# A change to a kernel

A Trainium2 kernel in raw Bass. Each change is traced through the code before it is run; then its result is given, and at the end why.

## The inputs

From the reference program:

~~~python
kernel_name = 'mk_gnn_ffn_d1_gnn_r32_28a0b5'
~~~

The reference program's inputs, by name, type and shape:

~~~text
x: float32 [50000, 256]
src: int32 [50000]
dst: int32 [50000]
L0_gnn_W1_l: float32 [256, 256]
L0_gnn_b1: float32 [256]
L0_gnn_W1_r: float32 [256, 256]
L0_gnn_W2_l: float32 [256, 256]
L0_gnn_b2: float32 [256]
L0_gnn_W2_r: float32 [256, 256]
L0_ffn_attention_mask: float32 [8, 1, 1, 128]
L0_ffn_wr: float32 [256, 1]
L0_ffn_br: float32 [1]
L0_ffn_w1: float32 [256, 1024]
L0_ffn_b1: float32 [1024]
L0_ffn_w2: float32 [1024, 256]
L0_ffn_b2: float32 [256]
~~~

## The kernel

This version passes the check below. Parts that the changes do not touch are left out, as marked.

~~~python
import concourse.bass as bass
from concourse import mybir
from contextlib import ExitStack
def gnn_ffn_kernel(nc, x, src, dst, W1_l, b1, W1_r, W2_l, b2, W2_r, wr, br, F1, fb1, F2, fb2, out):
    fp32, f32r = mybir.dt.float32, mybir.dt.float32r
    i32, u32 = mybir.dt.int32, mybir.dt.uint32
    ALU, ACT, AX = mybir.AluOpType, mybir.ActivationFunctionType, mybir.AxisListType
    ds = bass.ds
    N, D = x.shape
    E = dst.shape[0]
    H = F1.shape[1]
    P = 128
    KD, KH = D // P, H // P
    R, TN = 125, 4
    GN = R * TN
    NG = N // GN
    NE, TE, EC = 100, 5, P
    NT = N // NE
    NC = N // R
    EPS = 1e-5
    KSEL = N // 2 - 1
    EB = E // R
    OCT = 8
    MAIN_TURNS = -(-KSEL // (R * TN)) - 3
    MAIN = MAIN_TURNS * TN
    MAIN_OCTS = -(-MAIN // OCT)
    REST_PAIR = (MAIN_TURNS - 3) // 2
    assert MAIN_TURNS % 2 == 1 and REST_PAIR == MAIN_OCTS - 2
    REST_OCTS = -(-(KSEL // NC + 1) * (NC - MAIN) // (R * OCT))
    OVER_OCTS = 6
    OVER = OVER_OCTS * OCT
    OVER_MAX = -(-(NC - MAIN) // OVER)
    FAR = 1.0e6
    HALF_BITS = 16
    DIGITS = HALF_BITS // 2
    rec = nc.dram_tensor("edge_records", [2 * E + 2 * EC, 4], fp32).ap()
    h_dram = nc.dram_tensor("hidden", [N, D], fp32).ap()
    rest_dram = nc.dram_tensor("rest_rows", [(REST_OCTS + 1) * OCT * R, 2], i32).ap()
    stat_dram = nc.dram_tensor("row_stats", [N, 4], fp32).ap()
    ctx = ExitStack()
    with ctx:
        def sb(name, shape, dt=fp32):
            return ctx.enter_context(nc.sbuf_tensor("sb_" + name, shape, dt))
        def sems(prefix, names):
            return {n: ctx.enter_context(nc.semaphore(prefix + n)) for n in names.split()}
        ident_w, ones = sb("ident", [P, P + 2]), sb("ones", [P, P])
        ident = ident_w[:, 1:P + 1]
        ones_r = sb("ones_r", [P, P], f32r)
        iota_n, tile_base = sb("iota_n", [P, GN]), sb("tile_base", [P, NT])
# ... lines 50 to 71 left out
        stat = sb("stat", [R, NC, 4])
        X4, G4 = sb("X", [P, 4, TN, D]), sb("G", [P, 4, TE, D])
        X, XN, G, GB = X4[:, 0:2], X4[:, 2:4], G4[:, 0:2], G4[:, 2:4]
        O = sb("O", [R, 2, TN, D])
        S = sb("S", [P, 2, TE, NE])
        idx = sb("idx", [P, 4, TE], u32)
        edge_at = sb("edge_at", [P, 2, TE])
        ST, MV = sb("ST", [P, 2, TN + TE, 6]), sb("MV", [P, 2, TN + TE, 2])
        RT, RR, RP, NMR = (sb(n, [P, 2, TN + TE]) for n in ("RT", "RR", "RP", "NMR"))
        own_shift = sb("own_shift", [R, 2, TN])
        wdot = sb("wdot", [R, 2, TN])
        U = sb("U", [P, 4 * 2 * KD * GN], f32r)
        part = 2 * KD * GN
        XTH, XTL, ATH, ATL = (U[:, n * part:(n + 1) * part].rearrange("p (s k n) -> p s k n", s=2, k=KD)
                              for n in range(4))
        HTH, HTL = (U[:, n * KH * GN:(n + 1) * KH * GN].rearrange("p (h n) -> p h n", h=KH) for n in range(2))
        CTH, CTL = sb("CTH", [P, KD, GN], f32r), sb("CTL", [P, KD, GN], f32r)
        GL = sb("GL", [P, 2, GN])
        BG, X2, YO, BB = X[0:R], XN[0:R], G[0:R, :, 0:TN, :], O
        SG = sb("SG", [R, 2, TN, 4])
# ... lines 92 to 110 left out
        CH_MAX = -(-E // EC)
# ... lines 112 to 119 left out
        WIDE = NC + 1
        def wides(t, n, dt=fp32):
            flat = t[0:R].rearrange("p s k d -> p (s k d)")
            return [flat[:, i * WIDE:i * WIDE + NC] for i in range(n)]
# ... lines 124 to 127 left out
        banks = [ctx.enter_context(nc.psum_tensor(f"ps_{i}", [P, 512], fp32)) for i in range(8)]
        q = sems("q_", "again w1r dst_in src_in turned pool_const bias_ld w_ld w_hi w_lo ends carries "
                       "rest_set rest_out fix_ok fix_ga place listed blk_last_ok blk_idx row_in lo_done lo_row rec_done rec_out dve_step waited")
        a = sems("a_", "x0 x1 x2 x3 rec0 rec1 rec2 rec3 st0 st1 ga0 ga1 ga2 ga3 idx stats aggr sqrt rstd nmr nme xn gn S T A D hi lo h")
        fix_names = "done free rec idx in step aggr sqrt op sums rows row_step row_aggr row_sqrt row_in T lo D res st landed"
        fa, fb = sems("fa_", fix_names), sems("fb_", fix_names)
        b = sems("b_", "h0 h1 x0 x1 ga0 ga1 st0 st1 idx S Sw T A D hi lo x1s stats aggr sqrt rstd nmr dot prod tab base")
        c = sems("c_", "step counted total cand octs over8 over rest_in stat_done stat_out max8 tab8 idx sidx g0 g1 sc0 sc1 "
                       "x2 T hiT loT h1 gelu hhi hlo m2a m2b y")
        ctx.enter_context(nc.allow_non_contiguous_dma(reason="a few columns of the set-up"))
        block = ctx.enter_context(nc.Block())
        def rows_of(t, g):
            return t.rearrange("(g k p) d -> g p k d", k=TN, p=R)[ds(g, 1)].rearrange("g p k d -> (g p) k d")
        SPREAD = 16 * (R // 16)
        def load_rows(eng, tile, rows, done):
            eng.dma_start(tile[0:SPREAD], rows[0:SPREAD]).then_inc(done, 16)
            eng.dma_start(tile[SPREAD:R], rows[SPREAD:R]).then_inc(done, 16)
        def store_rows(eng, rows, tile, done):
            eng.dma_start(rows[0:SPREAD], tile[0:SPREAD]).then_inc(done, 16)
            eng.dma_start(rows[SPREAD:R], tile[SPREAD:R]).then_inc(done, 16)
        def operand(e, n):
            own = (n < KD) == (e is b)
            return own, n % KD, n % KD + (0 if own else KD)
# ... lines 151 to 157 left out
        def _(sp):
# ... lines 159 to 169 left out
            def load_x(g, s4, first):
                if not first:
                    sp.wait_ge(a["T"], KD * (g - 3))
                load_rows(sp, X4[0:R, s4], rows_of(x, g), a[f"x{s4}"])
            def load_records(g, s4):
                _, starts = nc.values_load_multi_w_load_instructions(lo_row[0:1, ds(TE * g, TE)], engines=[mybir.EngineType.SP],
                                                                     min_val=0, max_val=E)
                for j, start in enumerate(starts):
                    sp.dma_start(edge_tab[:, ds(TE * g + j, 1), :].rearrange("p a w -> p (a w)"),
                                 rec[ds(start, EC), :]).then_inc(a[f"rec{s4}"], 16)
            def store_h(g, s):
                sp.wait_ge(a["h"], g + 1)
                store_rows(sp, rows_of(h_dram, g), O[:, s], a[f"st{s}"])
# ... lines 183 to 185 left out
            def next_records(g, s4):
                sp.wait_ge(a["idx"], g + 1)
                load_records(g + 4, s4)
# ... lines 189 to 216 left out
            def repair(f, second):
                if second:
                    num = sp.value_load(fix_num[0:1, 0:1], min_val=0, max_val=NG)
                else:
                    num = num_a
                with sp.If(num > 0):
                    if not second:
                        for s in range(2):
                            sp.wait_ge(b[f"x{s}"], 32)
                            sp.wait_ge(b[f"h{s}"], 32)
                    with sp.Fori(0, num) as k:
                        g = sp.value_load(fix_list[0:1, ds(k, 1)], min_val=0, max_val=NG - 1)
                        start = sp.value_load(fix_start[0:1, ds(g, 1)], min_val=0, max_val=E)
                        chunks = sp.value_load(fix_chunks[0:1, ds(g, 1)], min_val=1, max_val=CH_MAX)
                        before = sp.value_load(fix_before[0:1, ds(g, 1)], min_val=0, max_val=NG * CH_MAX)
                        sp.dma_start(X[0:R, 0], rows_of(x, g)).then_inc(f["rows"], 16)
                        sp.dma_start(XN[0:R, 0], rows_of(h_dram if second else x, g)).then_inc(f["rows"], 16)
                        with sp.Fori(0, chunks) as j:
                            sp.wait_ge(f["free"], before + j + 1)
                            sp.dma_start(fix_rec[:, :], rec[ds(start + EC * j, EC), :]).then_inc(f["rec"], 16)
                        sp.wait_ge(f["res"], k + 1)
                        sp.dma_start(rows_of(out if second else h_dram, g), O[:, 0]).then_inc(f["st"], 16)
                        sp.wait_ge(f["st"], 16 * k + 16)
                        sp.sem_inc(f["landed"], 1)
                    if not second:
                        for g in range(2):
                            load_rows(sp, X[0:R, g], rows_of(x, g), q["again"])
                            load_rows(sp, XN[0:R, g], rows_of(h_dram, g), q["again"])
                        sp.wait_ge(q["again"], 4 * 32)
                sp.sem_inc(f["done"], 1)
            repair(fa, False)
            def load_h(g, s, first):
                if not first:
                    sp.wait_ge(b["T"], 2 * g - 2)
                load_rows(sp, XN[0:R, s], rows_of(h_dram, g), b[f"h{s}"])
            def load_xb(g, s, first):
                if not first:
                    sp.wait_ge(b["base"], g - 1)
                    sp.wait_ge(b["dot"], g - 1)
                load_rows(sp, X[0:R, s], rows_of(x, g), b[f"x{s}"])
            def store_base(g, s):
                sp.wait_ge(b["base"], g + 1)
                store_rows(sp, rows_of(out, g), O[:, s], b[f"st{s}"])
# ... lines 260 to 292 left out
        def _(pool):
            gp = nc.gpsimd
            def wait_apart(done, count):
                pool.wait_ge(done, count)
                gp.tensor_tensor(pool_scrap[:, :], ones[0:1, 0:1], ones[0:1, 0:1], ALU.mult)
            def iota(t, pattern, base, mult):
                return gp.iota(t, pattern, base=base, channel_multiplier=mult, allow_small_or_imprecise_dtypes=True)
# ... lines 300 to 304 left out
            gp.affine_select(out=tri[:, :], in_=tri[:, :], compare_op=ALU.is_gt, fill=0.0, base=0,
                             pattern=[[1, R]], channel_multiplier=-1)
            gp.memset(ones[:, :], 1.0)
            iota(thr[:, :], [[NE, TN]], 0, NE * TN)
            iota(iota_n[:, :], [[1, GN]], 0, 0)
# ... lines 310 to 325 left out
            def fetch(out_t, table, offsets, done):
                for j in range(offsets.shape[1]):
                    gp.indirect_dma_start(out=out_t[:, j], out_offset=None, in_=table,
                                          in_offset=bass.IndirectOffsetOnAxis(ap=offsets[:, j:j + 1], axis=0),
                                          bounds_check=N - 1, oob_is_err=False).then_inc(done, 16)
            def edge_sources(g, s, done):
                gp.tensor_copy(idx[:, s, :], edge_tab[:, ds(TE * g, TE), 0].bitcast(i32)).then_inc(done, 1)
                wait_apart(done, g + 1)
            def gather_x(g, s4, turn, first):
                pool.wait_ge(a[f"rec{s4}"], 16 * TE * (turn + 1))
                if not first:
                    pool.wait_ge(a["A"], KD * (g - 3))
                edge_sources(g, s4, a["idx"])
                fetch(G4[:, s4], x, idx[:, s4], a[f"ga{s4}"])
# ... lines 340 to 346 left out
            def repair(f, second):
                pool.wait_ge(q["fix_ok"], 1)
                num = pool.value_load(fix_num[0:1, 0:1], min_val=0, max_val=NG)
                with pool.If(num > 0):
                    with pool.Fori(0, num) as k:
                        g = pool.value_load(fix_list[0:1, ds(k, 1)], min_val=0, max_val=NG - 1)
                        chunks = pool.value_load(fix_chunks[0:1, ds(g, 1)], min_val=1, max_val=CH_MAX)
                        before = pool.value_load(fix_before[0:1, ds(g, 1)], min_val=0, max_val=NG * CH_MAX)
                        with pool.Fori(0, chunks) as j:
                            pool.wait_ge(f["rec"], 16 * (before + j) + 16)
                            pool.sem_inc(q["waited"], 1)
                            gp.tensor_copy(idx[:, 0, 0:1], fix_rec[:, 0:1].bitcast(i32)).then_inc(f["idx"], 1)
                            pool.wait_ge(f["idx"], before + j + 1)
                            pool.sem_inc(q["waited"], 1)
                            fetch((GB if second else G)[:, 0], h_dram if second else x, idx[:, 0, 0:1], q["fix_ga"])
                            pool.wait_ge(q["fix_ga"], 16)
                            gp.inc_swdge_sem([q["fix_ga"]], [16], mode="sub")
                            pool.sem_inc(f["in"], 1)
                pool.wait_ge(f["done"], 1)
            for s in range(2):
                pool.wait_ge(a[f"ga{2 + s}"], 16 * TE * (NG // 4))
                edge_sources(s, 2 + s, b["idx"])
            repair(fa, False)
            for s in range(2):
                pool.wait_ge(a[f"st{s}"], 32 * (NG // 2))
            def gather_h(g, s, first):
                if not first:
                    pool.wait_ge(b["A"], 2 * g - 2)
                    edge_sources(g, 2 + s, b["idx"])
                fetch(GB[:, s], h_dram, idx[:, 2 + s], b[f"ga{s}"])
# ... lines 377 to 382 left out
            def fetch_selected(n, s, octs_made, first=False, rest=False):
                pool.wait_ge(c["rest_in" if rest else "tab8"], 32 * octs_made if rest else octs_made)
                if not first:
                    pool.wait_ge(c["x2"], n - 1)
                gp.tensor_copy(ig[:, s, :], n_tab[:, ds(TN * n, TN)])
                gp.tensor_copy(iq[:, s, :], q_tab[:, ds(TN * n, TN)]).then_inc(c["idx"], 1)
                wait_apart(c["idx"], n + 1)
                fetch(SG[:, s], stat_dram, iq[:, s], c[f"g{s}"])
                fetch(BG[:, s], out, ig[:, s], c[f"g{s}"])
            def store_selected(n, s):
                pool.wait_ge(c["y"], 2 * n + 2)
                gp.tensor_copy(isc[:, s, :], n_tab[:, ds(TN * n, TN)]).then_inc(c["sidx"], 1)
                wait_apart(c["sidx"], n + 1)
                for k in range(TN):
                    gp.indirect_dma_start(out=out, out_offset=bass.IndirectOffsetOnAxis(ap=isc[:, s, k:k + 1], axis=0),
                                          in_=YO[:, s, k, :], in_offset=None,
                                          bounds_check=N - 1, oob_is_err=False).then_inc(c[f"sc{s}"], 16)
            def list_over(columns):
                for k in columns:
                    gp.indirect_dma_start(out=rest_dram, out_offset=bass.IndirectOffsetOnAxis(ap=over_at[:, k:k + 1], axis=0),
                                          in_=over_rows[:, k, :], in_offset=None,
                                          bounds_check=(REST_OCTS + 1) * OCT * R - 1, oob_is_err=False).then_inc(c["over"], 16)
            def pair(i):
                fetch_selected(2 * i + 3, 1, i + 2)
                store_selected(2 * i, 0)
                fetch_selected(2 * i + 4, 0, i + 3)
                store_selected(2 * i + 1, 1)
# ... lines 410 to 439 left out
        def _(dve):
            v = nc.vector
            taken = {}
            def after(ins, on):
                taken[on.name] = taken.get(on.name, 0) + 1
                ins.then_inc(on, 1)
                dve.wait_ge(on, taken[on.name])
            def weight_low(n):
                _, _, at, hi, lo = weights[n]
                dve.wait_ge(q["w_hi"], n + 1)
                after(v.tensor_tensor(lo[:, :, :].rearrange(flat), at, hi[:, :, :].rearrange(flat).bitcast(fp32),
                                      ALU.subtract), q["w_lo"])
# ... lines 452 to 465 left out
            dve.wait_ge(q["pool_const"], 2)
            v.tensor_scalar(blk_diag[:, :], ident[0:R, 0:R], dst_f[:, EB - 1:EB], None, ALU.mult)
            after(v.tensor_scalar(blk_ends[:, :], dst_f[:, 0:EB:EB - 1], 1.0, None, ALU.add), q["blk_last_ok"])
            v.tensor_tensor(goes_on[:, 1:EB], dst_f[:, 1:EB], dst_f[:, 0:EB - 1], ALU.is_equal)
# ... lines 470 to 518 left out
            for k in range(TN):
                v.tensor_scalar(wgb[k], wg[k].bitcast(i32), thr[:, k:k + 1], 0.0, ALU.is_lt, ALU.add,
                                accum_out=blk_cnt[:, k:k + 1])
            after(v.tensor_copy(lane_cnt[:, :], ones[0:R, 0:1]), st)
            after(v.scalar_tensor_tensor(lo_f[:, :], blk_f[:, :], float(EB), blk_cnt[:, :], ALU.mult, ALU.add), q["lo_done"])
            dve.wait_ge(q["turned"], 5)
# ... lines 525 to 527 left out
            dve.wait_ge(q["bias_ld"], 16 * 6)
            v.tensor_copy(ones_r[:, :], ones[:, :])
            v.tensor_scalar(bias_r[:, :, :].rearrange("p n d -> p (n d)"), iota_n[:, 0:1].broadcast_to([P, 1 * D]), 0.0, None, ALU.mult)
            after(v.tensor_copy(bias_hi[:, :, :], bias_in[:, :, :]), st)
            after(v.tensor_tensor(bias_h[:, :, :], bias_in[:, :, :], bias_hi[:, :, :].bitcast(fp32), ALU.subtract), st)
            after(v.tensor_scalar(bias_h[:, :, :], bias_h[:, :, :], ident[0:2, 1:2], None, ALU.mult), st)
            after(v.scalar_tensor_tensor(bias_r[0:2, :, :], bias_hi[:, :, :].bitcast(fp32), ident[0:2, 0:1], bias_h[:, :, :],
                                         ALU.mult, ALU.add), st)
            flag, first, number, chunk_f, listed, until, key = (t[:, :] for t in grp)
# ... lines 537 to 539 left out
            v.tensor_tensor(tile_cnt[:, :], bound[:, 1:NT + 1], bound[:, 0:NT], ALU.subtract)
            v.tensor_tensor(number, bound[:, TE:NT + 1:TE], bound[:, 0:NT:TE], ALU.subtract)
            v.tensor_scalar(first, bound[:, 0:NT:TE], ordered[:, 0:1], None, ALU.mult)
            after(v.tensor_scalar(unordered[:, :], ordered[:, :], -1.0, 1.0, ALU.mult, ALU.add), st)
            v.tensor_reduce(listed, tile_cnt[:, :].rearrange("p (g k) -> p g k", k=TE), AX.X, ALU.max)
            v.tensor_copy(fix_start[:, :], first)
            after(v.tensor_scalar(all_edges[:, :], unordered[:, :], float(E), None, ALU.mult), st)
# ... lines 547 to 552 left out
            v.tensor_reduce(fix_sum[:, :], flag, AX.X, ALU.add)
            v.tensor_tensor_scan(key, ones[0:1, 0:NG], flag, 0.0, ALU.mult, ALU.add)
            after(v.tensor_tensor(listed, chunk_f, flag, ALU.mult), st)
            v.tensor_tensor_scan(until, ones[0:1, 0:NG], listed, 0.0, ALU.mult, ALU.add)
            after(v.tensor_tensor(place[:, :], key, flag, ALU.mult), q["place"])
            v.tensor_tensor(number, until, listed, ALU.subtract)
# ... lines 559 to 568 left out
            def low_parts(g, s, e, blocks):
                for n in blocks:
                    own, d, bank = operand(e, n)
                    hi, lo = (XTH, XTL) if own else (ATH, ATL)
                    dve.wait_ge(e["hi"], 2 * KD * g + n + 1)
                    v.tensor_tensor(lo[:, s, d, :], banks[bank][:, 0:GN], hi[:, s, d, :].bitcast(fp32),
                                    ALU.subtract).then_inc(e["lo"], 1)
            def edge_ends(g, s, e, first):
                if not first:
                    dve.wait_ge(e["A"], KD * (g - 1))
                v.scalar_tensor_tensor(S[:, s], iota_n[:, :].rearrange("p (j n) -> p j n", j=TE), tile_base[:, ds(TE * g, 1)],
                                       edge_tab[:, ds(TE * g, TE), 1:2].broadcast_to([P, TE, NE]),
                                       ALU.add, ALU.is_equal).then_inc(e["S"], 1)
            def stats_a(g, s4, turn):
                s = s4 % 2
                dve.wait_ge(a[f"x{s4}"], 32 * (turn + 1))
                for k in range(TN):
                    v.bn_stats(ST[0:R, s, k, :], X4[0:R, s4, k, :])
                dve.wait_ge(a[f"ga{s4}"], 16 * TE * (turn + 1))
                for j in range(TE):
                    last = v.bn_stats(ST[:, s, TN + j, :], G4[:, s4, j, :])
                last.then_inc(a["stats"], 1)
                dve.wait_ge(a["stats"], g + 1)
                v.memset(dve_scrap[:, :], 0.0)
                for k in range(TN + TE):
                    rows = R if k < TN else P
                    last = v.bn_aggr(MV[0:rows, s, k, :], ST[0:rows, s, k, :])
                last.then_inc(a["aggr"], 1)
            def rstd_a(g, s):
                dve.wait_ge(a["sqrt"], g + 1)
                v.reciprocal(RR[:, s, :], RT[:, s, :]).then_inc(a["rstd"], 1)
                dve.wait_ge(a["rstd"], g + 1)
                v.scalar_tensor_tensor(NMR[:, s, :], MV[:, s, :, 0], -1.0, RR[:, s, :], ALU.mult, ALU.mult).then_inc(a["nmr"], 1)
                number = edge_tab[:, ds(TE * g, TE), 2]
                v.tensor_tensor(RP[:, s, TN:], RR[:, s, TN:], number, ALU.mult)
                dve.wait_ge(a["nmr"], g + 1)
                v.tensor_scalar(own_shift[:, s, :], NMR[0:R, s, 0:TN], 1.0, None, ALU.add)
                v.tensor_tensor(NMR[:, s, TN:], NMR[:, s, TN:], number, ALU.mult).then_inc(a["nme"], 1)
            def turn_a(g, s, next_s4=None, next_turn=None, first=False, last=False):
                if not last:
                    edge_ends(g + 1, 1 - s, a, first)
                    rstd_a(g + 1, 1 - s)
                low_parts(g, s, a, range(2 * KD))
                if next_s4 is not None:
                    stats_a(g + 3, next_s4, next_turn)
# ... lines 614 to 629 left out
            def counted(on, base, per):
                n = [0]
                def step_(ins):
                    n[0] += 1
                    assert n[0] <= per
                    ins.then_inc(on, 1)
                    dve.wait_ge(on, base + n[0])
                    dve.sem_inc(q["waited"], 1)
                return step_, n
            def repair(f, second):
                CHUNK_STEPS, ROW_STEPS = (4 if second else 7), (21 if second else 14)
                dve.wait_ge(q["fix_ok"], 1)
                num = dve.value_load(fix_num[0:1, 0:1], min_val=0, max_val=NG)
                with dve.If(num > 0):
                    with dve.Fori(0, num) as k:
# ... lines 645 to 649 left out
                        with dve.Fori(0, chunks) as j:
# ... lines 651 to 653 left out
                            if not second:
# ... lines 655 to 658 left out
                                chunk(v.tensor_scalar(GB[:, 0, 0, :], G[:, 0, 0, :], MV[:, 0, 0, 0:1], RR[:, 0, 0:1],
                                                      ALU.subtract, ALU.mult))
                            chunk(v.tensor_tensor(edge_at[:, 0, 0:1], fix_rec[:, 1:2], tile_base[:, ds(TE * g, 1)], ALU.subtract))
                            v.tensor_scalar(S[:, 0].rearrange("p k n -> p (k n)"), iota_n[:, :], edge_at[:, 0, 0:1], None,
                                            ALU.is_equal).then_inc(f["op"], 1)
# ... lines 664 to 675 left out
                        dve.sem_inc(q["waited"], 1)
                        def stats(aggr_done, sqrt_done, count):
                            for m in range(TN):
                                last = v.bn_stats(ST[0:R, 0, m, :], X[0:R, 0, m, :])
                            step_(last)
                            for m in range(TN):
                                last = v.bn_aggr(MV[0:R, 0, m, :], ST[0:R, 0, m, :])
                            last.then_inc(aggr_done, 1)
                            dve.wait_ge(sqrt_done, count)
                            step_(v.reciprocal(RR[0:R, 0, 0:TN], RT[0:R, 0, 0:TN]))
                        if not second:
# ... lines 687 to 738 left out
            def dots(s):
                for k in range(TN):
                    last = v.scalar_tensor_tensor(G[0:R, s, k, :], X[0:R, s, k, :], MV[0:R, s, k, 0:1], wr_row[:, :],
                                                  ALU.subtract, ALU.mult, accum_out=wdot[:, s, k:k + 1])
                return last
            def router_rows(g, s, then):
                v.tensor_scalar(RP[0:R, s, 0:TN], RR[0:R, s, 0:TN], 1.0, None, ALU.add)
                v.scalar_tensor_tensor(NMR[0:R, s, 0:TN], MV[0:R, s, 0:TN, 0], -1.0, RR[0:R, s, 0:TN], ALU.mult, ALU.mult)
                then(dots(s))
                then(v.tensor_tensor(wdot[:, s, :], wdot[:, s, :], RR[0:R, s, 0:TN], ALU.mult))
                v.tensor_copy(stat[:, ds(TN * g, TN), 0], MV[0:R, s, 0:TN, 0])
                v.tensor_copy(stat[:, ds(TN * g, TN), 1], RR[0:R, s, 0:TN])
                then(v.tensor_scalar(stat[:, ds(TN * g, TN), 2], wdot[:, s, :], br_col[:, 0:1], None, ALU.add))
# ... lines 752 to 767 left out
            def turn_b(g, s, turn, first, last=False):
                low_parts(g, s, b, range(KD))
                if not first:
                    x1_b(g - 2, s, turn - 1)
                low_parts(g, s, b, range(KD, 2 * KD))
                if first:
                    edge_ends(g + 2, s, b, False)
                else:
                    router_b(g - 2, s, not last)
# ... lines 777 to 856 left out
            def next_eight(m):
                v.max(m8[:, :], key).then_inc(c["max8"], 1)
                dve.wait_ge(c["max8"], 2 * m + 1)
                v.tensor_scalar(m8far[:, :], m8[:, :], 0.0, FAR, ALU.is_equal, ALU.mult)
                v.match_replace(key, m8[:, :], key, 0.0).then_inc(c["max8"], 1)
                dve.wait_ge(c["max8"], 2 * m + 2)
                v.tensor_scalar(n_tab[:, ds(OCT * m, OCT)], m8[:, :], float(-R), lane[:, 0:1], ALU.mult, ALU.add)
                v.scalar_tensor_tensor(q_tab[:, ds(OCT * m, OCT)], m8far[:, :], lane[:, 1:2], m8[:, :], ALU.add,
                                       ALU.subtract).then_inc(c["tab8"], 1)
                dve.wait_ge(c["tab8"], m + 1)
# ... lines 867 to 879 left out
            def norm_c(n, s, turn, first):
                dve.wait_ge(c[f"g{s}"], 2 * 16 * TN * (turn + 1))
                if not first:
                    dve.wait_ge(c["T"], KD * (n - 1))
                for k in range(TN):
                    last = v.tensor_scalar(X2[:, s, k, :], BG[:, s, k, :], SG[:, s, k, 0:1], SG[:, s, k, 1:2],
                                           ALU.subtract, ALU.mult)
                v.tensor_copy(w_sel[:, s, :], SG[:, s, :, 2])
                for k in range(TN):
                    last = v.scalar_tensor_tensor(BB[:, s, k, :], fb2_row[:, :], SG[:, s, k, 2:3], BG[:, s, k, :], ALU.mult, ALU.add)
                last.then_inc(c["x2"], 1)
            def low_c(n):
                for d in range(KD):
                    dve.wait_ge(c["hiT"], KD * n + d + 1)
                    v.tensor_tensor(CTL[:, d, :], banks[d][:, 0:GN], CTH[:, d, :].bitcast(fp32), ALU.subtract).then_inc(c["loT"], 1)
            def hidden_c(n, first):
                for h in range(KH):
                    dve.wait_ge(c["gelu"], KH * n + h + 1)
                    if not first and h == 0:
                        dve.wait_ge(c["m2b"], n)
                    v.tensor_copy(HTH[:, h, :], GL[:, h % 2, :]).then_inc(c["hhi"], 1)
                    dve.wait_ge(c["hhi"], KH * n + h + 1)
                    v.tensor_tensor(HTL[:, h, :], GL[:, h % 2, :], HTH[:, h, :].bitcast(fp32), ALU.subtract).then_inc(c["hlo"], 1)
            def result_c(n, s, turn, first, m):
                dve.wait_ge(c["m2a" if m == 0 else "m2b"], n + 1)
                if m == 0:
                    dve.wait_ge(c["x2"], n + 1)
                if not first and m == 0:
                    dve.wait_ge(c[f"sc{s}"], 16 * TN * turn)
                for k in (2 * m, 2 * m + 1):
                    last = v.scalar_tensor_tensor(YO[:, s, k, :], banks[6 + m][0:R, (k % 2) * D:(k % 2) * D + D],
                                                  w_sel[:, s, k:k + 1], BB[:, s, k, :], ALU.mult, ALU.add)
                last.then_inc(c["y"], 1)
            def turn_c(n, s, turn, first, last=False):
                hidden_c(n, first and s == 0)
                if not last:
                    norm_c(n + 1, 1 - s, turn + s, first and s == 0)
                result_c(n, s, turn, first, 0)
                if not last:
                    low_c(n + 1)
                result_c(n, s, turn, first, 1)
# ... lines 921 to 959 left out
        def _(act):
            s_ = nc.scalar
            def high_parts(g, s, e, first, blocks):
                for n in blocks:
                    own, d, bank = operand(e, n)
                    act.wait_ge(e["T" if own else "A"], KD * g + d + 1)
                    if not first and n == 0:
                        act.wait_ge(e["D"], g - 1)
                    s_.activation((XTH if own else ATH)[:, s, d, :], banks[bank][:, 0:GN], ACT.Copy).then_inc(e["hi"], 1)
            def sqrt_a(g, s):
                act.wait_ge(a["aggr"], g + 1)
                s_.activation(RT[:, s, :], MV[:, s, :, 1], ACT.Sqrt, bias=eps_col[:, 0:1]).then_inc(a["sqrt"], 1)
            def norm_rows(g, s4):
                s = s4 % 2
                act.wait_ge(a["nme"], g + 1)
                for k in range(TN):
                    rows = X4[0:R, s4, k, :]
                    last = s_.activation(rows, rows, ACT.Identity, bias=own_shift[:, s, k:k + 1], scale=RR[0:R, s, k:k + 1])
                last.then_inc(a["xn"], 1)
            def norm_edges(g, s4):
                s = s4 % 2
                act.wait_ge(a["nme"], g + 1)
                for j in range(TE):
                    rows = G4[:, s4, j, :]
                    last = s_.activation(rows, rows, ACT.Identity, bias=NMR[:, s, TN + j:TN + j + 1],
                                         scale=RP[:, s, TN + j:TN + j + 1])
                last.then_inc(a["gn"], 1)
            def relu_a(g, s, turn, first):
                act.wait_ge(a["D"], g + 1)
                if not first:
                    act.wait_ge(a[f"st{s}"], 32 * turn)
                for m in range(TN // 2):
                    last = s_.activation(O[:, s, 2 * m:2 * m + 2, :].rearrange("p k d -> p (k d)"),
                                         banks[4 + 2 * s + m][0:R, :], ACT.Relu)
                last.then_inc(a["h"], 1)
            def load_weight(n):
                w, k, at, _, _ = weights[n]
                if n >= len(convs):
                    act.wait_ge(q["w_lo"], n)
                act.dma_start(at.rearrange("p (k n) -> p k n", k=k), w.rearrange("(k p) n -> p k n", p=P)).then_inc(q["w_ld"], 16)
            def weight_high(n):
                _, _, at, hi, _ = weights[n]
                act.wait_ge(q["w_ld"], 16 * max(n + 1, len(convs)))
                if n == convs.index("w1r"):
                    act.wait_ge(q["w1r"], 2)
                s_.activation(hi[:, :, :].rearrange(flat), at, ACT.Copy).then_inc(q["w_hi"], 1)
            for n in range(len(convs)):
                load_weight(n)
            for n in range(len(convs)):
                weight_high(n)
            sqrt_a(0, 0)
            norm_edges(0, 0)
            norm_rows(0, 0)
            sqrt_a(1, 1)
            def turn_a(g, s4, turn, stage, last=False):
                s = s4 % 2
                high_parts(g, s, a, stage < 2, range(2 * KD))
                if not last or s4 < 2:
                    sqrt_a(g + 2, s)
                if not last or s4 < 3:
                    norm_edges(g + 1, (s4 + 1) % 4)
                    norm_rows(g + 1, (s4 + 1) % 4)
                if stage > 1:
                    relu_a(g - 2, s, turn - 1, stage < 4)
            F_1, F_2 = len(convs), len(convs) + 1
            for g in range(4):
                turn_a(g, g, g // 2, g)
                if g == 0:
                    load_weight(F_1)
                if g == 2:
                    weight_high(F_1)
            with act.Fori(1, NG // 4 - 1) as i:
                for n in range(4):
                    turn_a(4 * i + n, n, 2 * i + n // 2, 4)
            load_weight(F_2)
            for n in range(4):
                turn_a(NG - 4 + n, n, NG // 2 - 2 + n // 2, 4, True)
                if n == 1:
                    weight_high(F_2)
            for g in range(NG - 2, NG):
                relu_a(g, g % 2, g // 2, False)
            def repair(f, second):
                act.wait_ge(q["fix_ok"], 1)
                num = act.value_load(fix_num[0:1, 0:1], min_val=0, max_val=NG)
                with act.If(num > 0):
                    with act.Fori(0, num) as k:
                        if not second:
                            g = act.value_load(fix_list[0:1, ds(k, 1)], min_val=0, max_val=NG - 1)
                            chunks = act.value_load(fix_chunks[0:1, ds(g, 1)], min_val=1, max_val=CH_MAX)
                            before = act.value_load(fix_before[0:1, ds(g, 1)], min_val=0, max_val=NG * CH_MAX)
                            with act.Fori(0, chunks) as j:
                                act.wait_ge(f["aggr"], before + j + 1)
                                s_.activation(RT[:, 0, 0:1], MV[:, 0, 0, 1:2], ACT.Sqrt, bias=eps_col[:, 0:1]).then_inc(f["sqrt"], 1)
                        act.wait_ge(f["row_aggr"], k + 1)
                        s_.activation(RT[0:R, 0, 0:TN], MV[0:R, 0, 0:TN, 1], ACT.Sqrt,
                                      bias=eps_col[0:R, 0:1]).then_inc(f["row_sqrt"], 1)
                act.wait_ge(f["done"], 1)
            def base_b(g, s, turn, first):
                act.wait_ge(b["aggr"], g + 1)
                s_.activation(RT[0:R, s, 0:TN], MV[0:R, s, 0:TN, 1], ACT.Sqrt, bias=eps_col[0:R, 0:1]).then_inc(b["sqrt"], 1)
                act.wait_ge(b["nmr"], g + 1)
                if not first:
                    act.wait_ge(b[f"st{s}"], 32 * turn)
                for k in range(TN):
                    last = s_.activation(O[:, s, k, :], X[0:R, s, k, :], ACT.Identity, bias=NMR[0:R, s, k:k + 1],
                                         scale=RP[0:R, s, k:k + 1])
                last.then_inc(b["base"], 1)
            def edge_weights(g, s):
                act.wait_ge(b["S"], g + 1)
                for j in range(TE):
                    last = s_.activation(S[:, s, j, :], S[:, s, j, :], ACT.Copy, scale=edge_tab[:, ds(TE * g + j, 1), 2])
                last.then_inc(b["Sw"], 1)
            def turn_b(g, s, turn, stage, last=False):
                high_parts(g, s, b, stage < 2, range(2 * KD))
                if not last:
                    edge_weights(g + 1, 1 - s)
                if stage > 1:
                    base_b(g - 2, s, turn - 1, stage < 4)
            repair(fa, False)
            edge_weights(0, 0)
            for g in range(4):
                turn_b(g, g % 2, g // 2, g)
            with act.Fori(2, NG // 2 - 1) as i:
                turn_b(2 * i, 0, i, 4)
                turn_b(2 * i + 1, 1, i, 4)
            turn_b(NG - 2, 0, NG // 2 - 1, 4)
            turn_b(NG - 1, 1, NG // 2 - 1, 4, True)
            for s in range(2):
                base_b(NG - 2 + s, s, NG // 2 - 1, False)
            repair(fb, True)
            act.wait_ge(c["octs"], 1)
            pairs = act.value_load(oct_n[0:1, 0:1], min_val=REST_PAIR + 1, max_val=REST_PAIR + REST_OCTS)
            def high_c(n, first):
                for d in range(KD):
                    act.wait_ge(c["T"], KD * n + d + 1)
                    if not first and d == 0:
                        act.wait_ge(c["h1"], KH * n)
                    s_.activation(CTH[:, d, :], banks[d][:, 0:GN], ACT.Copy).then_inc(c["hiT"], 1)
            def turn_c(n, first, last=False):
                for h in range(KH):
                    act.wait_ge(c["h1"], KH * n + h + 1)
                    if not first or h >= 2:
                        act.wait_ge(c["hlo"], KH * n + h - 1)
                    s_.activation(GL[:, h % 2, :], banks[2 + h % 4][:, 0:GN], ACT.Gelu_apprx_tanh,
                                  bias=fb1_col[:, h:h + 1]).then_inc(c["gelu"], 1)
                if not last:
                    high_c(n + 1, False)
            high_c(0, True)
            turn_c(0, True)
            turn_c(1, False)
            with act.Fori(1, pairs + 1) as i:
                turn_c(2 * i, False)
                turn_c(2 * i + 1, False)
            turn_c(2 * pairs + 2, False, True)
        @block.tensor
        def _(pe):
            t = nc.tensor
            pe.wait_ge(q["pool_const"], 2)
            pe.wait_ge(q["blk_last_ok"], 1)
            t.matmul(banks[1][0:R, 0:1], ident_w[0:R, 0:R], blk_ends[:, 1:2], start=True, stop=True)
            t.matmul(banks[1][0:R, 1:2], ident_w[0:R, 2:R + 2], blk_ends[:, 0:1], start=True, stop=True).then_inc(q["turned"], 1)
            t.matmul(banks[0][0:R, 0:R], ones[0:R, 0:R], blk_diag[:, :], start=True, stop=True).then_inc(q["turned"], 1)
            pe.wait_ge(q["ends"], 1)
            for n in range(5):
                last = t.matmul(banks[2 + n // 4][0:1, R * (n % 4):R * (n % 4) + R], run_end[:, n:n + 1], ident[0:R, 0:R],
                                start=True, stop=True)
            last.then_inc(q["turned"], 1)
            pe.wait_ge(q["carries"], 1)
            for n in range(2):
                last = t.matmul(banks[4][0:R, n:n + 1], carry_row[:, n, :], ones[0:1, 0:1], start=True, stop=True)
            last.then_inc(q["turned"], 1)
            pe.wait_ge(q["w_ld"], 16 * len(convs))
            w1r_stage = weights[convs.index("w1r")][2]
            for k in range(KD):
                last = t.matmul(banks[3][:, 0:D], ones[:, :], w1r_stage[:, k * D:(k + 1) * D], start=(k == 0), stop=(k == KD - 1))
            last.then_inc(q["w1r"], 1)
            pe.wait_ge(q["lo_done"], 1)
            for k in range(TN):
                last = t.matmul(banks[5][0:1, R * k:R * k + R], lo_f[:, k:k + 1], ident[0:R, 0:R], start=True, stop=True)
            last.then_inc(q["turned"], 1)
            pe.wait_ge(q["place"], 1)
            t.matmul(banks[1][0:NG, 0:1], place[:, :], ones[0:1, 0:1], start=True, stop=True).then_inc(q["listed"], 1)
            pe.wait_ge(q["place"], 2)
            t.matmul(banks[2][0:1, 0:NG], lane[0:NG, 0:1], place_at, start=True, stop=True).then_inc(q["listed"], 1)
            pe.wait_ge(q["w_lo"], len(convs))
            def three(o, lh, ll, rh, rl, last, first=False):
                t.matmul(o, lh, rh, start=first, stop=False)
                t.matmul(o, lh, rl, start=False, stop=False)
                return t.matmul(o, ll, rh, start=False, stop=last)
            def transposes(rows, done):
                for d in range(KD):
                    for k in range(TN):
                        last = t.transpose(banks[d][:, R * k:R * k + R], rows[0:R, k, P * d:P * d + P], ident[0:R, 0:R])
                    last.then_inc(done, 1)
            def neighbours(edges, s, done):
                for d in range(KD):
                    for j in range(TE):
                        last = t.matmul(banks[KD + d][:, NE * j:NE * j + NE], edges[:, j, P * d:P * d + P], S[:, s, j, :],
                                        start=True, stop=True)
                    last.then_inc(done, 1)
            def dense(s, bias, wl, wr_, done):
                for k in range(TN):
                    o = banks[4 + 2 * s + k // 2][0:R, (k % 2) * D:(k % 2) * D + D]
                    if bias is not None:
                        t.matmul(o, ones_r[:, 0:R], bias_r[:, bias, :], start=True, stop=False)
                    for d in range(KD):
                        at = slice(R * k, R * k + R)
                        three(o, XTH[:, s, d, at], XTL[:, s, d, at], w_hi[wr_][:, d, :], w_lo[wr_][:, d, :], False,
                              bias is None and d == 0)
                        last = three(o, ATH[:, s, d, at], ATL[:, s, d, at], w_hi[wl][:, d, :], w_lo[wl][:, d, :], d == KD - 1)
                last.then_inc(done, 1)
            def inputs_a(g, s4, first):
                s = s4 % 2
                pe.wait_ge(a["gn"], g + 1)
                pe.wait_ge(a["S"], g + 1)
                if not first:
                    pe.wait_ge(a["lo"], 2 * KD * g - KD)
                neighbours(G4[:, s4], s, a["A"])
                pe.wait_ge(a["xn"], g + 1)
                if not first:
                    pe.wait_ge(a["lo"], 2 * KD * g)
                transposes(X4[:, s4], a["T"])
            def outputs_a(g, s, first):
                pe.wait_ge(a["lo"], 2 * KD * (g + 1))
                if not first:
                    pe.wait_ge(a["h"], g - 1)
                dense(s, None, "w1l", "w1r", a["D"])
            inputs_a(0, 0, True)
            for g in range(4):
                inputs_a(g + 1, (g + 1) % 4, False)
                outputs_a(g, g % 2, g < 2)
            with pe.Fori(1, NG // 4 - 1) as i:
                for n in range(4):
                    inputs_a(4 * i + (n + 1), (n + 1) % 4, False)
                    outputs_a(4 * i + n, n % 2, False)
            for n in range(4):
                if n < 3:
                    inputs_a(NG - 3 + n, n + 1, False)
                outputs_a(NG - 4 + n, n % 2, False)
            def inputs_b(g, s, turn, first):
                pe.wait_ge(b[f"h{s}"], 32 * (turn + 1))
                if not first:
                    pe.wait_ge(b["lo"], 2 * KD * g - KD)
                transposes(XN[:, s], b["T"])
                pe.wait_ge(b[f"ga{s}"], 16 * TE * (turn + 1))
                pe.wait_ge(b["Sw"], g + 1)
                if not first:
                    pe.wait_ge(b["lo"], 2 * KD * g)
                neighbours(GB[:, s], s, b["A"])
            def outputs_b(g, s, first):
                pe.wait_ge(b["lo"], 2 * KD * (g + 1))
                if not first:
                    pe.wait_ge(b["x1s"], g - 1)
                dense(s, 0, "w2l", "w2r", b["D"])
            def repair(f, second):
                pe.wait_ge(q["fix_ok"], 1)
                num = pe.value_load(fix_num[0:1, 0:1], min_val=0, max_val=NG)
                with pe.If(num > 0):
                    with pe.Fori(0, num) as k:
                        g = pe.value_load(fix_list[0:1, ds(k, 1)], min_val=0, max_val=NG - 1)
                        chunks = pe.value_load(fix_chunks[0:1, ds(g, 1)], min_val=1, max_val=CH_MAX)
                        before = pe.value_load(fix_before[0:1, ds(g, 1)], min_val=0, max_val=NG * CH_MAX)
                        with pe.Fori(0, chunks) as j:
                            pe.wait_ge(f["op"], before + j + 1)
                            for d in range(KD + 1):
                                rows = GB[:, 0, 0, P * d:P * d + P] if d < KD else ones[:, :]
                                last = t.matmul(banks[KD + d][:, 0:GN], rows, S[:, 0].rearrange("p k n -> p (k n)"),
                                                start=True, stop=True)
                            last.then_inc(f["sums"], 1)
                        pe.wait_ge(f["row_in"], k + 1)
                        transposes(XN[:, 0], f["T"])
                        pe.wait_ge(f["lo"], k + 1)
                        dense(0, 0 if second else None, "w2l" if second else "w1l", "w2r" if second else "w1r", f["D"])
                pe.wait_ge(f["done"], 1)
            pe.wait_ge(a["h"], NG)
            repair(fa, False)
            inputs_b(0, 0, 0, True)
            for g in range(2):
                inputs_b(g + 1, (g + 1) % 2, (g + 1) // 2, False)
                outputs_b(g, g % 2, True)
            with pe.Fori(1, NG // 2 - 1) as i:
                for s in range(2):
                    inputs_b(2 * i + s + 1, 1 - s, i + s, False)
                    outputs_b(2 * i + s, s, False)
            inputs_b(NG - 1, 1, NG // 2 - 1, False)
            outputs_b(NG - 2, 0, False)
            outputs_b(NG - 1, 1, False)
            pe.wait_ge(b["x1s"], NG)
            repair(fb, True)
            for level in range(2):
                with pe.Fori(0, DIGITS) as i:
                    pe.wait_ge(c["counted"], i + (DIGITS * level + 1))
                    t.matmul(banks[0][0:R, 0:3], ones[0:R, 0:R], lane_cnt3[:, :], start=True, stop=True).then_inc(c["total"], 1)
            ties = wgb[3]
            pe.wait_ge(c["counted"], 2 * DIGITS + 1)
            t.matmul(banks[0][0:R, 0:1], ones[0:R, 0:R], lane_cnt[:, :], start=True, stop=True)
            t.matmul(banks[1][0:R, 0:NC], tri[:, :], ties, start=True, stop=True)
            t.matmul(banks[2][0:R, 0:NC], ones[0:R, 0:R], ties, start=True, stop=True).then_inc(c["total"], 1)
            pe.wait_ge(c["counted"], 2 * DIGITS + 2)
            t.matmul(banks[7][0:1, 0:R], over_cnt[:, :], ident[0:R, 0:R], start=True, stop=True)
            t.matmul(banks[7][0:R, P:P + 1], tri[:, :], over_cnt[:, :], start=True, stop=True)
            t.matmul(banks[7][0:R, P + 1:P + 2], ones[0:R, 0:R], over_cnt[:, :], start=True, stop=True).then_inc(c["total"], 1)
            pe.wait_ge(q["w_lo"], len(weights))
            pe.wait_ge(c["octs"], 1)
            pairs = pe.value_load(oct_n[0:1, 0:1], min_val=REST_PAIR + 1, max_val=REST_PAIR + REST_OCTS)
            def rows_c(n, s, first):
                pe.wait_ge(c["x2"], n + 1)
                if not first:
                    pe.wait_ge(c["loT"], KD * n)
                transposes(X2[:, s], c["T"])
            def turn_c(n, s, first, last_turn=False):
                pe.wait_ge(c["loT"], KD * (n + 1))
                for h in range(KH):
                    if not first or h >= 4:
                        pe.wait_ge(c["gelu"], KH * n + h - 3)
                    o = banks[2 + h % 4][:, 0:GN]
                    for d in range(KD):
                        at = slice(P * h, P * h + P)
                        t.matmul(o, f1_hi[:, d, at], CTH[:, d, :], start=(d == 0), stop=False)
                        t.matmul(o, f1_hi[:, d, at], CTL[:, d, :], start=False, stop=False)
                        last = t.matmul(o, f1_lo[:, d, at], CTH[:, d, :], start=False, stop=(d == KD - 1))
                    last.then_inc(c["h1"], 1)
                for k in range(TN):
                    if k == TN - 1 and not last_turn:
                        rows_c(n + 1, 1 - s, False)
                    if not first and k % 2 == 0:
                        pe.wait_ge(c["y"], 2 * n - 1 + k // 2)
                    o = banks[6 + k // 2][0:R, (k % 2) * D:(k % 2) * D + D]
                    for h in range(KH):
                        if k == 0:
                            pe.wait_ge(c["hlo"], KH * n + h + 1)
                        at = slice(R * k, R * k + R)
                        last = three(o, HTH[:, h, at], HTL[:, h, at], f2_hi[:, h, :], f2_lo[:, h, :], h == KH - 1, h == 0)
                    if k % 2:
                        last.then_inc(c["m2a" if k == 1 else "m2b"], 1)
            rows_c(0, 0, True)
            turn_c(0, 0, True)
            turn_c(1, 1, False)
            with pe.Fori(1, pairs + 1) as i:
                for s in range(2):
                    turn_c(2 * i + s, s, False)
            turn_c(2 * pairs + 2, 0, False, True)
_INS = ["x", "src", "dst", "L0_gnn_W1_l", "L0_gnn_b1", "L0_gnn_W1_r", "L0_gnn_W2_l", "L0_gnn_b2", "L0_gnn_W2_r",
        "L0_ffn_wr", "L0_ffn_br", "L0_ffn_w1", "L0_ffn_b1", "L0_ffn_w2", "L0_ffn_b2"]
def kernel(**inputs):
    import numpy as np
    import concourse.bacc as bacc
    from concourse.bass_utils import run_bass_kernel_spmd
    nc = bacc.Bacc("TRN2", target_bir_lowering=False, num_devices=1)
    arrays, args = {}, []
    for name in _INS:
        a = np.ascontiguousarray(inputs[name])
        arrays["in_" + name] = a
        args.append(nc.dram_tensor("in_" + name, a.shape, mybir.dt.from_np(a.dtype), kind="ExternalInput").ap())
    n, d = inputs["x"].shape
    args.append(nc.dram_tensor("result", [n, d], mybir.dt.float32, kind="ExternalOutput").ap())
    gnn_ffn_kernel(nc, *args)
    r = run_bass_kernel_spmd(nc, [arrays], core_ids=[0])
    return r.results[0]["result"]
~~~

## The check

Each version is built for the chip and then run in the instruction-level simulator with its race detector on. The run must end, and the outputs must be finite and agree with the reference within bounds. A version can fail by a data race, a semaphore race, a deadlock, NaN or inf, wrong values, a read of memory that it has not written, or a refusal by the build. The simulator fills memory that was never written with NaN and refuses most reads of bytes that still belong to an earlier tile.

## Change 1, to the kernel above

~~~diff
--- before.py
+++ after.py
@@ -1168,6 +1168,9 @@
                               bias is None and d == 0)
                         last = three(o, ATH[:, s, d, at], ATL[:, s, d, at], w_hi[wl][:, d, :], w_lo[wl][:, d, :], d == KD - 1)
                 last.then_inc(done, 1)
+            def keep_going(count):
+                for _ in range(count):
+                    t.transpose(banks[7][:, 0:R], ones[0:R, :], ident[0:R, 0:R])
             def inputs_a(g, s4, first):
                 s = s4 % 2
                 pe.wait_ge(a["gn"], g + 1)
@@ -1184,6 +1187,8 @@
                 if not first:
                     pe.wait_ge(a["h"], g - 1)
                 dense(s, None, "w1l", "w1r", a["D"])
+            pe.wait_ge(a["ga0"], 16 * TE)
+            keep_going(24)
             inputs_a(0, 0, True)
             for g in range(4):
                 inputs_a(g + 1, (g + 1) % 4, False)
@@ -1233,6 +1238,8 @@
                 pe.wait_ge(f["done"], 1)
             pe.wait_ge(a["h"], NG)
             repair(fa, False)
+            pe.wait_ge(b["ga0"], 16)
+            keep_going(28)
             inputs_b(0, 0, 0, True)
             for g in range(2):
                 inputs_b(g + 1, (g + 1) % 2, (g + 1) // 2, False)
@@ -1292,6 +1299,8 @@
                         last = three(o, HTH[:, h, at], HTL[:, h, at], f2_hi[:, h, :], f2_lo[:, h, :], h == KH - 1, h == 0)
                     if k % 2:
                         last.then_inc(c["m2a" if k == 1 else "m2b"], 1)
+            pe.wait_ge(c["g0"], 2 * 16 * TN)
+            keep_going(16)
             rows_c(0, 0, True)
             turn_c(0, 0, True)
             turn_c(1, 1, False)
~~~

### Trace

1. The diff, hunk by hunk.
 - Hunk 1 adds `keep_going(count)`: fp32 transposes of `ones[0:R, :]` through `ident[0:R, 0:R]` into `banks[7][:, 0:R]`, with no increment.
 - Hunk 2 makes PE wait `a["ga0"]` ≥ 16·TE = 80, then issue 24 transposes.
 - Hunk 3, after `repair(fa, False)`, makes PE wait `b["ga0"]` ≥ 16, then issue 28.
 - Hunk 4, before `rows_c(0, 0, True)`, makes PE wait `c["g0"]` ≥ 2·16·TN = 128, then issue 16.

2. Operands. `ones[0:R, :]` is [125, 128], the identity is [125, 125], and the output is [128, 125] fp32, 500 bytes of one 2 KiB bank. `gp.memset(ones...)` and the identity are set-up work that PE meets through `pe.wait_ge(q["pool_const"], 2)`, and earlier PE lines read both. TensorE may write PSUM. The operands are legal and written.

3. Bank 7 at hunk 2. Earlier printed PE writes use banks 0 to 5. The next user is `dense(1, ...)`, k = 2 and 3, at `banks[4 + 2 + 1]`, issued later by PE. The skill page on PSUM says matmuls complete in program order, so writes land in order. Do leftover has_written bits harm dense? With bias None, `first` is true at d = 0 for k = 2, so start=True clears them. For k = 3 the group of k = 2 is already finished. ACT reads bank 7 only after `a["D"]` ≥ 2. This closes.

4. Semaphore at hunk 2. `fetch` posts TE = 5 DMAs of 16 to `a["ga0"]`, total 80. The next batch on the slot is g = 4, behind `pool.wait_ge(a["A"], KD * (g - 3))`. A["A"] rises only when PE runs `inputs_a`, after this wait. So 80 means exactly the first five DMAs. No cycle forms either, since the first gather needs only records.

5. Bank 7 at hunk 3. `pe.wait_ge(a["h"], NG)` puts every relu read of bank 7 before. The printed fa repair on PE uses `banks[KD + d]` = 2, 3, 4, the transposes on 0 and 1, and dense(0) on 4 and 5; D = 256 gives KD = 2. `f["done"]` follows. Bank 7 is free, and the first stage-b dense(1) uses start=True with bias at k = 2.

6. Semaphore at hunk 3. `fetch(GB[:, s], h_dram, idx[:, 2 + s], b[f"ga{s}"])` runs `for j in range(offsets.shape[1])`: j = 0..4, each `.then_inc(done, 16)`. Pool has no wait between the five. Values can therefore be 0, up to 80, with five DMAs in flight on one semaphore. Can 16 be met by more than one set of increments? The DMA skill page says each DMA's engines finish independently, and that with two DMAs in flight on one semaphore, early completions of one fill the count meant for another. Sixteen can be DMA 0 complete, or parts of DMA 0 and DMA 1. The wait at 16 is thus not tied to any one increment.

7. Is that hidden by another order? PE's preceding waits include `a["h"]`, `q["fix_ok"]` and `fa_done`; none needs the five gathers landed. Pool's next gather on the slot waits for `b["A"]`, too late to help. The transposes read nothing gathered, so no data is spoiled and `inputs_b` waits for the full 80 afterwards. The fault lies in the wait itself. Contrast `act.wait_ge(q["w_ld"], 16 * max(n + 1, len(convs)))`, which waits for every load in flight, and the `32 * (turn + 1)` waits after `load_rows`; these meet only full totals. Here the count is a fifth of the total.

8. Semaphore at hunk 4. `fetch_selected(0, 0)` posts 4 + 4 DMAs of 16 to `c["g0"]`, exactly 128. The refill n = 2 waits `c["x2"]` ≥ 1, which DVE posts after its own wait for 128. No different increments can meet 128, and no deadlock arises because PE's work is not needed for this first fetch beyond `c["total"]`, already issued.

9. Bank 7 at hunk 4. PE wrote it for `over_cnt` before `c["total"]`; DVE reads that result in omitted lines. The old first later write followed `c["x2"]`; the new one follows only `c["octs"]` and `c["g0"]`, the latter behind `tab8`. Whether all DVE reads precede those signals is not printed, so this remains a possible race and is not claimed.

10. Weighing. Arithmetic results are unchanged, and most bank uses close. The one printed fault is the partial wait on `b["ga0"]`, present on every run since five DMAs always share the semaphore. A race detector that judges waits by their possible increments should report it as a semaphore race; the unseen bank 7 reads in selection come later in the run.

Verdict before the run: it fails with a semaphore race (chance of passing: 20 in 100).

### Result

The version failed with a semaphore race.

~~~text
SemaphoreRace: PE (I-10526) waits for semaphore $203 b_ga0 >= 16, which can be met by Pool (I-2064) (incremented it to 16) and also by Pool (I-2076) (incremented it to 80): on hardware the wait may pass after either.
~~~

## Trying a fix

Step 6 found this: the PE wait is `pe.wait_ge(b["ga0"], 16)`, and the Pool increments reaching 16 and 80 are the first and fifth gathers of `gather_h`. A repair must count all TE gathers, 80, as hunk 2 does; the other two added waits already count their full totals.

~~~diff
--- before.py
+++ after.py
@@ -1239,5 +1239,5 @@
             pe.wait_ge(a["h"], NG)
             repair(fa, False)
-            pe.wait_ge(b["ga0"], 16)
+            pe.wait_ge(b["ga0"], 16 * TE)
             keep_going(28)
             inputs_b(0, 0, 0, True)
~~~

Only all five gathers together reach 80. The next batch on the slot waits for `b["A"]` >= 2, which PE raises after this wait, so no later increment can meet it and no cycle forms; `inputs_b` needs the same 80 anyway. The first fault may have hidden one: the 16 transposes write `banks[7]`, and the selection's DVE reads of it are left out. They likely precede `c["octs"]`, so passing is favoured. Chance of passing: 82 in 100.

The patched version passed the check.

The run confirms that 80, the full total, closes the race; the patched version was not run on a chip. All of the change stays, but the filler gives up its start at 16. "A repair must count all TE gathers" is too strong: the transposes read only `ones` and `ident`, so no gather need be waited for. The bank 7 order rested on left-out DVE lines and was a guess; this pass shows no race there.

## Why change 1 failed

The deciding rule is in the message and agrees with the Trainium skill's page on DMA bandwidth and descriptors: with several DMAs in flight on one semaphore, part counts from later ones can fill the count meant for the first.

Before the change, `inputs_b` waited for `16 * TE * (turn + 1)` before `neighbours` read the gathered rows. That wait still stands, so by the code passing the new one early would change only when the filler starts.

The trace in hindsight. The forecast before the first run was right, by the right cause. Step 6 decided it, and step 7 correctly noted that no data is spoiled.

Step 9 is false in "the new one follows only `c["octs"]` and `c["g0"]`": the printed `pe.wait_ge(q["w_lo"], len(weights))` also stands before it, after the bank 7 matmuls on `over_cnt`.

Step 9's doubt rested on left-out DVE lines. The patched version keeps the hunk with `keep_going(16)`, and the simulator accepts that access. The waits of steps 4 and 8, 80 and 128, also stay in the patched version.

To carry over. When a new wait is put on a semaphore that several DMAs in flight share, with no wait between them, check that its count is the full total of all of them, even if the work behind it reads none of their data.
